# Reordering per-step work on the scalar, vector and GpSimd queues of the pipelined ViT block (patch rounding, weight rounding, value and x2T evacuation)

A Trainium2 kernel in raw Bass, reviewed for correctness before it was run.

## The reference

~~~python
import numpy as np
import jax
import jax.numpy as jnp
def _softmax(x, axis=-1):
    return jax.nn.softmax(x, axis=axis)
def _gelu(x):
    return jax.nn.gelu(x, approximate=True)
def _silu(x):
    return jax.nn.silu(x)
def _sigmoid(x):
    return jax.nn.sigmoid(x)
def _layernorm(x, axis=-1, eps=1e-05):
    m = jnp.mean(x, axis=axis, keepdims=True)
    v = jnp.var(x, axis=axis, keepdims=True)
    return (x - m) / jnp.sqrt(v + eps)
def _scatter_add(tgt, idx, src, axis=0):
    return tgt.at[idx].add(src)
def _segment_sum(src, seg, n):
    return jax.ops.segment_sum(src, seg, n)
kernel_name = 'mk_vit_tower_d1_tok_img1024_r4_75a554'
def setup_inputs(seed: int=0):
    np.random.seed(seed)
    _w = jnp.asarray
    def _rec_inputs():
        import jax
        import jax.numpy as jnp
        _rk = jax.random.key(seed)
        x = -0.00016672 + 0.999947 * jax.random.normal(jax.random.fold_in(_rk, 1), (64, 3, 224, 224), jnp.float32)
        return x
    x = _rec_inputs()
    def _L0_tok_setup():
        import jax, jax.numpy as jnp
        import numpy as np
        P = 16
        DIM = 256
        CH = 3
        H = W_IMG = 96
        BATCH = 64
        PATCH_DIM = CH * P * P
        def positional_embedding(dim):
            d = dim // 2
            w = jnp.power(10000.0 * jnp.ones(d, dtype=jnp.float32), 2.0 * jnp.arange(d, dtype=jnp.float32) / d)
            sin = jnp.sin(w)
            cos = jnp.cos(w)
            return jnp.stack([sin, cos], axis=1).reshape(-1)
        key = jax.random.key(seed)
        k1, k2, k3 = jax.random.split(key, 3)
        x = jax.random.normal(k1, (BATCH, CH, H, W_IMG), dtype=jnp.float32)
        W = jax.random.normal(k2, (DIM, PATCH_DIM), dtype=jnp.float32) * (1.0 / np.sqrt(PATCH_DIM))
        b = jax.random.normal(k3, (DIM,), dtype=jnp.float32) * 0.02
        return {'x': x, 'W': W, 'b': b}
    _L0_tok_all = _L0_tok_setup()
    _L0_tok_in = {k: v for k, v in _L0_tok_all.items() if k in ('W', 'b')}
    del _L0_tok_all
    def _L0_attn_setup():
        import jax, jax.numpy as jnp
        import numpy as np
        D_MODEL = 256
        SCALE = float(np.sqrt(D_MODEL))
        key = jax.random.key(seed)
        k1, k2, k3 = jax.random.split(key, 3)
        input_data = jax.random.normal(k1, (4, 512, D_MODEL), dtype=jnp.float32)
        qk = jax.random.normal(k2, (D_MODEL, D_MODEL), dtype=jnp.float32) / SCALE
        ov = jax.random.normal(k3, (D_MODEL, D_MODEL), dtype=jnp.float32) / SCALE
        return {'input_data': input_data, 'qk': qk, 'ov': ov}
    _L0_attn_all = _L0_attn_setup()
    _L0_attn_in = {k: v for k, v in _L0_attn_all.items() if k in ('qk', 'ov')}
    del _L0_attn_all
    def _L0_ffn_setup():
        import jax, jax.numpy as jnp
        import numpy as np
        DIM = 256
        def _reference_tuple_inner(x, W_r, W_k, W_v, mu_r, mu_k):
            B, T, C = x.shape
            x_prev = jnp.concatenate([jnp.zeros((B, 1, C), x.dtype), x[:, :-1, :]], axis=1)
            xr = mu_r * x + (1.0 - mu_r) * x_prev
            xk = mu_k * x + (1.0 - mu_k) * x_prev
            r = jax.nn.sigmoid(jnp.einsum('btc,dc->btd', xr, W_r))
            k = jnp.einsum('btc,dc->btd', xk, W_k)
            k_act = jnp.square(jax.nn.relu(k))
            out = r * jnp.einsum('btc,dc->btd', k_act, W_v)
            new_state = x[:, -1, :]
            return (out, new_state)
        key = jax.random.key(seed)
        ks = jax.random.split(key, 6)
        B, T, C = (8, 512, DIM)
        x = jax.random.normal(ks[0], (B, T, C), dtype=jnp.float32)
        s = 1.0 / np.sqrt(C)
        W_r = jax.random.uniform(ks[1], (C, C), jnp.float32, -s, s)
        W_k = jax.random.uniform(ks[2], (C, C), jnp.float32, -s, s)
        W_v = jax.random.uniform(ks[3], (C, C), jnp.float32, -s, s)
        mu_r = jax.random.uniform(ks[4], (C,), jnp.float32)
        mu_k = jax.random.uniform(ks[5], (C,), jnp.float32)
        return {'x': x, 'W_r': W_r, 'W_k': W_k, 'W_v': W_v, 'mu_r': mu_r, 'mu_k': mu_k}
    _L0_ffn_all = _L0_ffn_setup()
    _L0_ffn_in = {k: v for k, v in _L0_ffn_all.items() if k in ('W_r', 'W_k', 'W_v', 'mu_r', 'mu_k')}
    del _L0_ffn_all
    return {'x': x, 'L0_tok_W': _L0_tok_in['W'], 'L0_tok_b': _L0_tok_in['b'], 'L0_attn_qk': _L0_attn_in['qk'], 'L0_attn_ov': _L0_attn_in['ov'], 'L0_ffn_W_r': _L0_ffn_in['W_r'], 'L0_ffn_W_k': _L0_ffn_in['W_k'], 'L0_ffn_W_v': _L0_ffn_in['W_v'], 'L0_ffn_mu_r': _L0_ffn_in['mu_r'], 'L0_ffn_mu_k': _L0_ffn_in['mu_k']}
def reference(x, L0_tok_W, L0_tok_b, L0_attn_qk, L0_attn_ov, L0_ffn_W_r, L0_ffn_W_k, L0_ffn_W_v, L0_ffn_mu_r, L0_ffn_mu_k):
    import jax
    import jax.numpy as jnp
    def _L0_tok_ref(x, W, b):
        import jax, jax.numpy as jnp
        import numpy as np
        P = 16
        DIM = 256
        CH = 3
        H = W_IMG = 96
        BATCH = 64
        PATCH_DIM = CH * P * P
        def positional_embedding(dim):
            d = dim // 2
            w = jnp.power(10000.0 * jnp.ones(d, dtype=jnp.float32), 2.0 * jnp.arange(d, dtype=jnp.float32) / d)
            sin = jnp.sin(w)
            cos = jnp.cos(w)
            return jnp.stack([sin, cos], axis=1).reshape(-1)
        n, c, h_full, w_full = x.shape
        h, w = (h_full // P, w_full // P)
        patches = x.reshape(n, c, h, P, w, P)
        patches = patches.transpose(0, 2, 4, 3, 5, 1)
        patches = patches.reshape(n, h * w, P * P * c)
        y = jnp.einsum('npd,ed->npe', patches, W) + b
        pos = positional_embedding(DIM)
        return y + pos
    def _L0_attn_ref(input_data, qk, ov):
        import jax, jax.numpy as jnp
        import numpy as np
        D_MODEL = 256
        SCALE = float(np.sqrt(D_MODEL))
        S = input_data.shape[1]
        scores = jnp.einsum('bsd,de,bte->bst', input_data, qk, input_data) / SCALE
        causal = jnp.tril(jnp.ones((S, S), dtype=bool))
        scores = jnp.where(causal, scores, -jnp.inf)
        attn = jax.nn.softmax(scores, axis=-1)
        return jnp.einsum('bst,btd,de->bse', attn, input_data, ov)
    def _L0_ffn_ref(x, W_r, W_k, W_v, mu_r, mu_k):
        import jax, jax.numpy as jnp
        import numpy as np
        DIM = 256
        def _reference_tuple_inner(x, W_r, W_k, W_v, mu_r, mu_k):
            B, T, C = x.shape
            x_prev = jnp.concatenate([jnp.zeros((B, 1, C), x.dtype), x[:, :-1, :]], axis=1)
            xr = mu_r * x + (1.0 - mu_r) * x_prev
            xk = mu_k * x + (1.0 - mu_k) * x_prev
            r = jax.nn.sigmoid(jnp.einsum('btc,dc->btd', xr, W_r))
            k = jnp.einsum('btc,dc->btd', xk, W_k)
            k_act = jnp.square(jax.nn.relu(k))
            out = r * jnp.einsum('btc,dc->btd', k_act, W_v)
            new_state = x[:, -1, :]
            return (out, new_state)
        return _reference_tuple_inner(x, W_r, W_k, W_v, mu_r, mu_k)[0]
    h = _L0_tok_ref(x, L0_tok_W, L0_tok_b)
    h = h + _L0_attn_ref(_layernorm(h, axis=-1), L0_attn_qk, L0_attn_ov)
    h = h + _L0_ffn_ref(_layernorm(h, axis=-1), L0_ffn_W_r, L0_ffn_W_k, L0_ffn_W_v, L0_ffn_mu_r, L0_ffn_mu_k)
    return h
_drawn_inputs = setup_inputs
def setup_inputs(seed=0):
    import zlib
    import numpy as np
    out = dict(_drawn_inputs(seed))
    spreads = {}
    factors = {'L0_tok_b': 2.85, 'L0_ffn_W_r': 2.709, 'L0_ffn_mu_r': 8.0}
    for name, (base, spread) in spreads.items():
        noise = np.random.default_rng([zlib.crc32(name.encode()), seed]).standard_normal(out[name].shape)
        drawn = base * np.exp(spread * noise) if base else spread * noise
        out[name] = jnp.asarray(drawn.astype(out[name].dtype))
    for name, factor in factors.items():
        out[name] = (out[name] * factor).astype(out[name].dtype)
    return out
~~~

## The kernel before

This version passed the check below.

~~~python
from contextlib import ExitStack
import concourse.bass as bass
from concourse import mybir
import numpy as np
F32 = mybir.dt.float32
F32R = mybir.dt.float32r
ALU = mybir.AluOpType
ACT = mybir.ActivationFunctionType
AX = mybir.AxisListType
N, CH, IMG, PS, D = 64, 3, 224, 16, 256
G = IMG // PS
T = G * G
TT = T // 2
PAIR = 2 * T
DC = D // 128
PIXELS = CH * PS * PS
PC = PIXELS // 128
PG = PC // 2
STEPS = N // 2
SCALE = 1.0 / 16.0
EPS = 1e-5
MASKED = -(2.0 ** 126)
UNROLL = 2
PEELED = 5
LOOPED = (STEPS - 2 - PEELED) // UNROLL * UNROLL
LAST = 3
WARM = {(0, "Z"): 40, (1, "X6"): 10, (2, "X6"): 14, (STEPS, "Y5"): 6, (STEPS, "X6"): 8, (STEPS, "X7"): 6,
        (STEPS, "Y2"): 30, (STEPS, "Y4"): 8, (STEPS + 1, "Y5"): 16, (STEPS + 1, "Y3"): 10}
Z_PLAN = {"X1": [], "Y3r": [(0, range(PC))], "X2": [(1, range(3))], "Y2": [], "X4": [(1, range(3, PC))]}
Z_PLANS = {0: {"X1": [(0, range(PC)), (1, (0,))], "Y3r": [], "X2": [(1, (1, 2))], "Y2": [], "X4": [(1, range(3, PC))]},
           1: {"X1": [(0, range(PC))], "Y3r": [(1, (0,))], "X2": [(1, (1, 2))], "Y2": [], "X4": [(1, range(3, PC))]}}
class At:
    def __init__(self, off, base=None):
        self.off, self.base = off, base
    def __add__(self, k):
        return At(self.off + k, self.base)
    def times(self, k, c=0):
        return k * self.off + c if self.base is None else self.base * k + (k * self.off + c)
def due(count):
    return not isinstance(count, int) or count > 0
def live(s):
    if s.base is not None:
        return True, True, True, True, True
    k = s.off
    return k + 1 < STEPS, k < STEPS, 1 <= k <= STEPS, 2 <= k <= STEPS + 1, 3 <= k <= STEPS + 2
def mixes(X, xr, xk):
    return (xr, xk) if X else (xk, xr)
def block_kernel(nc, x, Wp, b, qk, ov, Wr, Wk, Wv, mu_r, mu_k, pos, out):
    with ExitStack() as ctx:
        def sb(name, shape, dt=F32):
            return ctx.enter_context(nc.sbuf_tensor(name, shape, dt))
        def ps(name):
            return ctx.enter_context(nc.psum_tensor(name, [128, 2, 512], F32))
        def sem(name):
            return ctx.enter_context(nc.semaphore(name))
        ident = sb("ident", [128, 128])
        mask_f = sb("mask_f", [TT, 2, TT])
        ident_r = sb("ident_r", [TT, TT], F32R)
        mask_r = sb("mask_r", [TT, 2, TT], F32R)
        minus_half = sb("minus_half", [TT, 4])
        bias = sb("bias", [128, DC])
        pos_s = sb("pos_s", [128, DC])
        mur = sb("mur", [128, DC])
        muk = sb("muk", [128, DC])
        raw_p = sb("raw_p", [128, PC, D])
        WpH, WpL = sb("WpH", [128, PC, D], F32R), sb("WpL", [128, PC, D], F32R)
        raw = [sb(f"raw_{n}", [128, DC, D]) for n in ("qk", "ov", "Wr", "Wk", "Wv")]
        qkH, qkL = sb("qkH", [128, DC, D], F32R), sb("qkL", [128, DC, D], F32R)
        ovH, ovL = sb("ovH", [128, DC, D], F32R), sb("ovL", [128, DC, D], F32R)
        WrH, WrL = sb("WrH", [128, DC, D], F32R), sb("WrL", [128, DC, D], F32R)
        WkH, WkL = sb("WkH", [128, DC, D], F32R), sb("WkL", [128, DC, D], F32R)
        WvH, WvL = sb("WvH", [128, DC, D], F32R), sb("WvL", [128, DC, D], F32R)
        mix_weights = list(zip(raw, (qkH, ovH, WrH, WkH, WvH), (qkL, ovL, WrL, WkL, WvL)))
        pix = [sb(f"pix{k}", [128, PC, PAIR]) for k in range(2)]
        patH, patL = sb("patH", [128, PC, PAIR], F32R), sb("patL", [128, PC, PAIR], F32R)
        hT = sb("hT", [128, DC, PAIR])
        h = [sb(f"h{k}", [TT, 4, D]) for k in range(2)]
        xn = sb("xn", [TT, 4, D])
        xnTH, xnTL = sb("xnTH", [128, DC, PAIR], F32R), sb("xnTL", [128, DC, PAIR], F32R)
        qH, qL = sb("qH", [128, DC, PAIR], F32R), sb("qL", [128, DC, PAIR], F32R)
        VH, VL = sb("VH", [TT, 4, D], F32R), sb("VL", [TT, 4, D], F32R)
        P = sb("P", [TT, 2, 3 * TT])
        PTH, PTL = sb("PTH", [TT, 2, 3 * TT], F32R), sb("PTL", [TT, 2, 3 * TT], F32R)
        h2 = [sb(f"h2_{k}", [TT, 4, D]) for k in range(2)]
        xn2 = sb("xn2", [TT, 4, D])
        x2T = sb("x2T", [128, DC, 2, T + 1])
        dif = sb("dif", [128, DC, PAIR])
        xr, xk = sb("xr", [128, DC, PAIR]), sb("xk", [128, DC, PAIR])
        xrH, xrL = sb("xrH", [128, DC, PAIR], F32R), sb("xrL", [128, DC, PAIR], F32R)
        xkH, xkL = sb("xkH", [128, DC, PAIR], F32R), sb("xkL", [128, DC, PAIR], F32R)
        kk = sb("kk", [128, DC, PAIR])
        kkH, kkL = sb("kkH", [128, DC, PAIR], F32R), sb("kkL", [128, DC, PAIR], F32R)
        gate = sb("gate", [128, DC, PAIR])
        res = [sb(f"res{k}", [TT, 4, D]) for k in range(2)]
        stat = {v: sb(f"stat{v}", [TT, 4, 6]) for v in "XY"}
        mean_gap = {v: sb(f"mean_gap{v}", [TT, 4]) for v in "XY"}
        neg_mean2 = {v: sb(f"neg_mean2{v}", [TT, 4]) for v in "XY"}
        m2_eps = {v: sb(f"m2_eps{v}", [TT, 4]) for v in "XY"}
        var_eps = {v: sb(f"var_eps{v}", [TT, 4]) for v in "XY"}
        neg_mean = {v: sb(f"neg_mean{v}", [TT, 4]) for v in "XY"}
        rstd = {v: sb(f"rstd{v}", [TT, 4]) for v in "XY"}
        shift = {v: sb(f"shift{v}", [TT, 4]) for v in "XY"}
        neg_max = sb("neg_max", [TT, 2, 2])
        exp_bias = sb("exp_bias", [TT, 2, 2])
        row_sum = sb("row_sum", [TT, 2, 2])
        row_inv = sb("row_inv", [TT, 2, 2])
        psX, psW, psY, psZ = ps("psX"), ps("psW"), ps("psY"), ps("psZ")
        s_wp = [sem(f"wp_loaded{g}") for g in range(PG)]
        s_first = [sem(f"first_pair_loaded{g}") for g in range(PG)]
        s_w = [sem(f"weight_loaded{n}") for n in range(5)]
        s_cols = sem("columns_loaded")
        s_z0 = sem("memsets")
        s_const = sem("pool_constants")
        s_round = sem("ident_and_mask_rounded")
        s_zero = sem("x2T_zeroed")
        s_bias = sem("bias_summed")
        s_wph, s_wpl = sem("wp_high"), sem("wp_low")
        s_wh, s_wl = sem("weights_high"), sem("weights_low")
        s_pix = [sem(f"pix_loaded{k}") for k in range(2)]
        s_zh, s_zl = sem("patches_high"), sem("patches_low")
        s_zl_pool = sem("patches_low_by_pool")
        s_zp, s_ze = sem("embed_pe"), sem("embedded")
        s_x1, s_x2, s_x3, s_x4, s_x5, s_x6, s_x7 = (sem(f"x{k}_pe") for k in range(1, 8))
        s_h = sem("h_in_token_layout")
        s_bn = {v: sem(f"bn{v}") for v in "XY"}
        s_parts = {v: sem(f"variance_parts{v}") for v in "XY"}
        s_var = {v: sem(f"var{v}") for v in "XY"}
        s_rstd = {v: sem(f"rstd_done{v}") for v in "XY"}
        s_shift = {v: sem(f"shift_done{v}") for v in "XY"}
        s_norm = {v: sem(f"normed{v}_by_scalar") for v in "XY"}
        s_norm_dve = {v: sem(f"normed{v}_by_vector") for v in "XY"}
        s_x2h, s_x2l = sem("xnT_high"), sem("xnT_low")
        s_x3h, s_x3l = sem("q_high"), sem("q_low")
        s_vh, s_vl = sem("values_high"), sem("values_low")
        s_max, s_ebias, s_exp, s_inv = (
            sem("neg_max_done"), sem("exp_bias_done"), sem("exp_done"), sem("inverse_done"))
        s_pth, s_ptl = sem("expT_high"), sem("expT_low")
        s_h2 = sem("h2_done")
        s_y2, s_y3r, s_y3k, s_y4, s_y5 = (sem(f"y{k}_pe") for k in ("2", "3r", "3k", "4", "5"))
        s_x2T, s_dif = sem("x2T_done"), sem("dif_done")
        s_xr, s_xk = sem("xr_done"), sem("xk_done")
        s_xrh, s_xkh, s_xrl, s_xkl = sem("xr_high"), sem("xk_high"), sem("xr_low"), sem("xk_low")
        s_tanh, s_relu, s_kk, s_kkh, s_kkl = (
            sem("tanh_done"), sem("relu_done"), sem("square_done"), sem("square_high"), sem("square_low"))
        s_gated, s_sum = sem("gated"), sem("result")
        s_out = [sem(f"stored{k}") for k in range(2)]
        block = ctx.enter_context(nc.Block())
        def schedule(eng, prologue, step):
            prologue()
            for s in range(PEELED):
                step(At(s), s)
            with eng.Fori(0, LOOPED, UNROLL) as base:
                for j in range(UNROLL):
                    step(At(PEELED + j, base), PEELED + j)
            for s in range(PEELED + LOOPED, STEPS + LAST):
                step(At(s), s)
        @block.sync
        def _(sp):
            def prologue():
                for g in range(PG):
                    sp.dma_start(pix[0][:, 2 * g:2 * g + 2, :], x[0, :, 2 * g:2 * g + 2, :]).then_inc(s_first[g], 16)
                sp.wait_ge(s_first[PG - 1], 16)
                sp.dma_start(pix[1][:], x[1]).then_inc(s_pix[1], 16)
            def step(s, k):
                Z, X, U, V, W = live(s)
                w = s + -3
                if s.base is not None or s.off + 2 < STEPS:
                    pair = (s + 2).times(1)
                    if s.base is not None:
                        pair = nc.s_assert_within(pair, 0, STEPS - 1, skip_runtime_bounds_check_because=
                                                  "the loop's last step is STEPS - 3")
                    sp.wait_ge(s_zp, s.times(DC, DC))
                    src = x[bass.ds(pair, 1)].rearrange("n p c t -> p (n c) t")
                    sp.dma_start(pix[k % 2][:], src).then_inc(s_pix[k % 2], 16)
                if W:
                    sp.wait_ge(s_sum, w.times(2, 2))
                    dst = out[bass.ds(w.times(1), 1)].rearrange("w t p d -> p (w t) d")
                    sp.dma_start(dst, res[(k - 3) % 2][:]).then_inc(s_out[(k - 3) % 2], 16)
            schedule(sp, prologue, step)
            for k in range(2):
                sp.wait_ge(s_out[k], 16 * (STEPS // 2))
        @block.gpsimd
        def _(pool):
            def prologue():
                pool.memset(ident[:], 0.0).then_inc(s_z0, 1)
                pool.memset(mask_f[:], 0.0).then_inc(s_z0, 1)
                pool.memset(minus_half[:], -0.5).then_inc(s_const, 1)
                pool.wait_ge(s_z0, 2)
                pool.affine_select(out=ident[:], in_=ident[:], compare_op=ALU.not_equal, fill=1.0,
                                   base=0, pattern=[[-1, 128]], channel_multiplier=1).then_inc(s_const, 1)
                pool.affine_select(out=mask_f[:], in_=mask_f[:], compare_op=ALU.is_ge, fill=MASKED,
                                   base=0, pattern=[[0, 2], [-1, TT]], channel_multiplier=1).then_inc(s_const, 1)
                pool.wait_ge(s_const, 3)
                patches_low(At(0), 0)
            def patches_low(z, k):
                pool.wait_ge(s_zh, z.times(PG, 2))
                pool.tensor_tensor(patL[:, 2:4, :], pix[k % 2][:, 2:4, :], patH[:, 2:4, :].bitcast(F32),
                                   ALU.subtract).then_inc(s_zl_pool, 1)
            def rstd_of(v, a):
                pool.wait_ge(s_var[v], a.times(1, 1))
                pool.tensor_tensor(rstd[v][:], var_eps[v][:], minus_half[:], ALU.pow).then_inc(s_rstd[v], 1)
                pool.wait_ge(s_rstd[v], a.times(1, 1))
                pool.wait_ge(s_parts[v], a.times(5, 5))
                pool.tensor_tensor(shift[v][:], neg_mean[v][:], rstd[v][:], ALU.mult).then_inc(s_shift[v], 1)
            def low(c, full, high, o):
                return pool.tensor_tensor(o[:, c, :], full[:, c, :], high[:, c, :].bitcast(F32), ALU.subtract)
            def step(s, k):
                Z, X, U, V, W = live(s)
                u, v, w, z = s + -1, s + -2, s + -3, s + 1
                if Z and k in Z_PLANS:
                    patches_low(z, k + 1)
                if X:
                    rstd_of("X", s)
                if Z and k not in Z_PLANS:
                    patches_low(z, k + 1)
                if U:
                    rstd_of("Y", u)
                if V and X:
                    for c in range(DC):
                        pool.wait_ge(s_kkh, v.times(DC, c + 1))
                        low(c, kk, kkH, kkL).then_inc(s_kkl, 1)
                if U:
                    for c in range(DC):
                        pool.wait_ge(s_xrh, u.times(DC, c + 1))
                        low(c, xr, xrH, xrL).then_inc(s_xrl, 1)
                if U and X:
                    for c in range(DC):
                        pool.wait_ge(s_xkh, u.times(DC, c + 1))
                        low(c, xk, xkH, xkL).then_inc(s_xkl, 1)
            schedule(pool, prologue, step)
        @block.scalar
        def _(act):
            def copy(o, i):
                return act.activation(o, i, ACT.Copy)
            def patches_high(k, g):
                return copy(patH[:, 2 * g:2 * g + 2, :], pix[k % 2][:, 2 * g:2 * g + 2, :])
            def tokens(z, m):
                read = z.times(2)
                if due(read):
                    act.wait_ge(s_x1, read)
                act.wait_ge(s_zp, z.times(DC, m + 1))
                act.activation(hT[:, m, :], psZ[:, m, 0:PAIR], ACT.Identity, bias=bias[:, m:m + 1]).then_inc(s_ze, 1)
            def normed(v, a, src, dst):
                act.wait_ge(s_shift[v], a.times(1, 1))
                for t in (0, 1):
                    act.activation(dst[:, t, :], src[:, t, :], ACT.Identity,
                                   bias=shift[v][:, t:t + 1], scale=rstd[v][:, t:t + 1]).then_inc(s_norm[v], 1)
            def highs(a, s_src, src, dst, s_done):
                for c in range(DC):
                    act.wait_ge(s_src, a.times(DC, c + 1))
                    copy(dst[:, c, :], src[:, c, 0:PAIR]).then_inc(s_done, 1)
            def weight_high(n):
                act.wait_ge(s_w[n], 16)
                copy(mix_weights[n][1][:], mix_weights[n][0][:]).then_inc(s_wh, 1)
            def prologue():
                for g in range(PG):
                    act.dma_start(raw_p[:, 2 * g:2 * g + 2, :], Wp[:, 2 * g:2 * g + 2, :]).then_inc(s_wp[g], 16)
                for dst, src in ((pos_s, pos), (bias, b), (mur, mu_r), (muk, mu_k)):
                    act.dma_start(dst[:], src).then_inc(s_cols, 16)
                act.wait_ge(s_const, 3)
                copy(ident_r[:], ident[0:TT, 0:TT]).then_inc(s_round, 1)
                copy(mask_r[:], mask_f[:]).then_inc(s_round, 1)
                for g in range(PG):
                    act.wait_ge(s_wp[g], 16)
                    copy(WpH[:, 2 * g:2 * g + 2, :], raw_p[:, 2 * g:2 * g + 2, :]).then_inc(s_wph, 1)
                    act.wait_ge(s_first[g], 16)
                    patches_high(0, g).then_inc(s_zh, 1)
                for n, w in enumerate((qk, ov, Wr, Wk, Wv)):
                    act.dma_start(raw[n][:], w).then_inc(s_w[n], 16)
                act.wait_ge(s_bias, 1)
                for m in range(DC):
                    tokens(At(0), m)
                weight_high(0)
            def step(s, k):
                Z, X, U, V, W = live(s)
                u, v, w, z = s + -1, s + -2, s + -3, s + 1
                def patch_group(g):
                    if Z:
                        if g == 0:
                            act.wait_ge(s_pix[(k + 1) % 2], z.times(8, 8 * ((k + 1) % 2)))
                            act.wait_ge(s_zp, z.times(DC))
                        patches_high(k + 1, g).then_inc(s_zh, 1)
                if k in Z_PLANS:
                    for g in range(PG):
                        patch_group(g)
                if U:
                    for i in range(2):
                        act.wait_ge(s_x6, u.times(2, i + 1))
                        copy(PTH[:, i, :], psW[0:TT, i, 0:3 * TT]).then_inc(s_pth, 1)
                if X:
                    read = s.times(4, -4)
                    if due(read):
                        act.wait_ge(s_h2, read)
                    for j in range(2):
                        act.wait_ge(s_x1, s.times(2, j + 1))
                        copy(h[k % 2][:, 2 * j:2 * j + 2, :],
                             psX[0:TT, j, :].rearrange("p (t d) -> p t d", t=2)).then_inc(s_h, 1)
                if k not in Z_PLANS:
                    patch_group(0)
                    patch_group(1)
                def tanh(bank):
                    for c in range(DC):
                        act.wait_ge(s_y3r, v.times(DC, c + 1))
                        act.activation(gate[:, c, :], bank[:, c, 0:PAIR], ACT.Tanh, scale=0.5).then_inc(s_tanh, 1)
                if V and k != STEPS + 1:
                    tanh(psY)
                if k not in Z_PLANS:
                    patch_group(2)
                if X:
                    normed("X", s, h[k % 2], xn)
                if V:
                    for c in range(DC):
                        act.wait_ge(s_y3k, v.times(DC, c + 1))
                        act.activation(kk[:, c, :], psY[:, c, 0:PAIR], ACT.Relu).then_inc(s_relu, 1)
                if X:
                    highs(s, s_x2, psX, xnTH, s_x2h)
                if V:
                    highs(v, s_kk, kk, kkH, s_kkh)
                if k == STEPS + 1:
                    tanh(psW)
                if U:
                    normed("Y", u, h2[(k - 1) % 2], xn2)
                if Z:
                    tokens(z, 0)
                if X:
                    highs(s, s_x3, psX, qH, s_x3h)
                if k == 0:
                    weight_high(1)
                if X:
                    for i in range(2):
                        act.wait_ge(s_x5, s.times(2, i + 1))
                        copy(VH[:, 2 * i:2 * i + 2, :],
                             psW[0:TT, i, :].rearrange("p (t d) -> p t d", t=2)).then_inc(s_vh, 1)
                if k == 0:
                    for n in range(2, 5):
                        weight_high(n)
                if U:
                    mixed = u.times(DC)
                    if due(mixed):
                        act.wait_ge(s_xk, mixed)
                    else:
                        act.wait_ge(s_zero, 1)
                    for c in range(DC):
                        act.wait_ge(s_y2, u.times(DC, c + 1))
                        copy(x2T[:, c, :, 1:T + 1],
                             psY[:, c, 0:PAIR].rearrange("p (i t) -> p i t", i=2)).then_inc(s_x2T, 1)
                    for mix in mixes(X, (s_xr, xr, xrH, s_xrh), (s_xk, xk, xkH, s_xkh)):
                        highs(u, *mix)
                if X:
                    act.wait_ge(s_ebias, s.times(1, 1))
                    for i in range(2):
                        for q in range(2):
                            lo, hi = (0, TT) if q == 0 else (TT, 3 * TT)
                            act.activation(P[:, i, lo:hi], psX[0:TT, i, lo:hi], ACT.Exp,
                                           bias=exp_bias[:, q, i:i + 1], scale=SCALE,
                                           accum_out=row_sum[:, q, i:i + 1]).then_inc(s_exp, 1)
                if Z:
                    tokens(z, 1)
            schedule(act, prologue, step)
        @block.vector
        def _(dve):
            def low(o, full, high):
                return dve.tensor_tensor(o, full, high.bitcast(F32), ALU.subtract)
            def patches_low(k, g):
                two = slice(2 * g, 2 * g + 2)
                return low(patL[:, two, :], pix[k % 2][:, two, :], patH[:, two, :])
            def statistics(v, a, src):
                for t in range(4):
                    if v == "X":
                        dve.wait_ge(s_h, a.times(2, t // 2 + 1))
                    else:
                        dve.wait_ge(s_h2, a.times(4, t + 1))
                    dve.bn_stats(stat[v][:, t, :], src[:, t, :]).then_inc(s_bn[v], 1)
                mean_e, m2_e, mean_o, m2_o = (stat[v][:, :, j] for j in (1, 2, 4, 5))
                dve.wait_ge(s_bn[v], a.times(4, 4))
                dve.tensor_tensor(mean_gap[v][:], mean_e, mean_o, ALU.subtract).then_inc(s_parts[v], 1)
                dve.scalar_tensor_tensor(neg_mean2[v][:], mean_e, -1.0, mean_o, ALU.mult, ALU.subtract
                                         ).then_inc(s_parts[v], 1)
                dve.scalar_tensor_tensor(m2_eps[v][:], m2_e, D * EPS, m2_o, ALU.add, ALU.add
                                         ).then_inc(s_parts[v], 1)
                dve.wait_ge(s_parts[v], a.times(5, 1))
                dve.scalar_tensor_tensor(mean_gap[v][:], mean_gap[v][:], 0.25, mean_gap[v][:], ALU.mult, ALU.mult
                                         ).then_inc(s_parts[v], 1)
                dve.wait_ge(s_parts[v], a.times(5, 2))
                dve.tensor_scalar_mul(neg_mean[v][:], neg_mean2[v][:], 0.5).then_inc(s_parts[v], 1)
                dve.wait_ge(s_parts[v], a.times(5, 4))
                dve.scalar_tensor_tensor(var_eps[v][:], m2_eps[v][:], 1.0 / D, mean_gap[v][:], ALU.mult, ALU.add
                                         ).then_inc(s_var[v], 1)
            def normed(v, a, src, dst):
                dve.wait_ge(s_shift[v], a.times(1, 1))
                for t in (2, 3):
                    dve.tensor_scalar(dst[:, t, :], src[:, t, :], rstd[v][:, t:t + 1], shift[v][:, t:t + 1],
                                      ALU.mult, ALU.add).then_inc(s_norm_dve[v], 1)
            def lows(a, s_high, src, high, dst, s_done):
                for c in range(DC):
                    dve.wait_ge(s_high, a.times(DC, c + 1))
                    low(dst[:, c, :], src[:, c, 0:PAIR], high[:, c, :]).then_inc(s_done, 1)
            def weight_low(n):
                dve.wait_ge(s_wh, n + 1)
                full, high, lo = mix_weights[n]
                low(lo[:], full[:], high[:]).then_inc(s_wl, 1)
            def prologue():
                dve.memset(x2T[:, :, :, 0:1], 0.0).then_inc(s_zero, 1)
                for g in range(PG):
                    two = slice(2 * g, 2 * g + 2)
                    dve.wait_ge(s_wph, g + 1)
                    low(WpL[:, two, :], raw_p[:, two, :], WpH[:, two, :]).then_inc(s_wpl, 1)
                    if g != 1:
                        dve.wait_ge(s_zh, g + 1)
                        patches_low(0, g).then_inc(s_zl, 1)
                dve.wait_ge(s_cols, 16 * 4)
                dve.tensor_tensor(bias[:], bias[:], pos_s[:], ALU.add).then_inc(s_bias, 1)
                weight_low(0)
            def step(s, k):
                Z, X, U, V, W = live(s)
                u, v, w, z = s + -1, s + -2, s + -3, s + 1
                def gated():
                    for c in range(DC):
                        if k == STEPS + 1:
                            dve.wait_ge(s_tanh, v.times(DC, c + 1))
                        dve.wait_ge(s_y4, v.times(DC, c + 1))
                        dve.scalar_tensor_tensor(gate[:, c, :], gate[:, c, :], 1.0, psY[:, c, 0:PAIR],
                                                 ALU.add, ALU.mult).then_inc(s_gated, 1)
                def patch_group(g):
                    if Z:
                        dve.wait_ge(s_zh, z.times(PG, g + 1))
                        patches_low(k + 1, g).then_inc(s_zl, 1)
                if k in Z_PLANS:
                    patch_group(0)
                    patch_group(2)
                if U:
                    for i in range(2):
                        dve.wait_ge(s_pth, u.times(2, i + 1))
                        low(PTL[:, i, :], psW[0:TT, i, 0:3 * TT], PTH[:, i, :]).then_inc(s_ptl, 1)
                if W:
                    stored = w.times(8, -8 * ((k - 3) % 2))
                    if due(stored):
                        dve.wait_ge(s_out[(k - 3) % 2], stored)
                    for j in range(2):
                        two = slice(2 * j, 2 * j + 2)
                        dve.wait_ge(s_y5, w.times(2, j + 1))
                        dve.scalar_tensor_tensor(res[(k - 3) % 2][:, two, :],
                                                 psY[0:TT, j, :].rearrange("p (t d) -> p t d", t=2), 0.5,
                                                 h2[(k - 3) % 2][:, two, :], ALU.mult, ALU.add).then_inc(s_sum, 1)
                if k not in Z_PLANS:
                    patch_group(0)
                if X:
                    statistics("X", s, h[k % 2])
                if k not in Z_PLANS:
                    patch_group(2)
                if X:
                    normed("X", s, h[k % 2], xn)
                if U:
                    read = u.times(2, -2)
                    if due(read):
                        dve.wait_ge(s_sum, read)
                    if due(u.times(4)):
                        dve.wait_ge(s_h2, u.times(4))
                    dve.wait_ge(s_exp, u.times(4, 4))
                    dve.reciprocal(row_inv[:], row_sum[:]).then_inc(s_inv, 1)
                    dve.wait_ge(s_inv, u.times(1, 1))
                    for t in range(4):
                        i, q = t // 2, t % 2
                        dve.wait_ge(s_x7, u.times(2, i + 1))
                        dve.scalar_tensor_tensor(h2[(k - 1) % 2][:, t, :], psW[0:TT, i, q * D:(q + 1) * D],
                                                 row_inv[:, q, i:i + 1], h[(k - 1) % 2][:, t, :],
                                                 ALU.mult, ALU.add).then_inc(s_h2, 1)
                    statistics("Y", u, h2[(k - 1) % 2])
                if X and not Z:
                    lows(s, s_x2h, psX, xnTH, xnTL, s_x2l)
                if V:
                    for c in range(DC):
                        dve.wait_ge(s_relu, v.times(DC, c + 1))
                        dve.tensor_tensor(kk[:, c, :], psY[:, c, 0:PAIR], kk[:, c, :], ALU.mult).then_inc(s_kk, 1)
                if V and not X:
                    for c in range(DC):
                        dve.wait_ge(s_kkh, v.times(DC, c + 1))
                        low(kkL[:, c, :], kk[:, c, :], kkH[:, c, :]).then_inc(s_kkl, 1)
                if X and Z:
                    lows(s, s_x2h, psX, xnTH, xnTL, s_x2l)
                if U:
                    normed("Y", u, h2[(k - 1) % 2], xn2)
                if X:
                    lows(s, s_x3h, psX, qH, qL, s_x3l)
                if k == 0:
                    for n in range(1, 5):
                        weight_low(n)
                def mixed(c, mu, o):
                    return dve.scalar_tensor_tensor(o[:, c, :].rearrange("p (i t) -> p i t", i=2),
                                                    dif[:, c, :].rearrange("p (i t) -> p i t", i=2),
                                                    mu[:, c:c + 1], x2T[:, c, :, 0:T], ALU.mult, ALU.add)
                if U:
                    if due(u.times(DC)):
                        dve.wait_ge(s_xk, u.times(DC))
                    for c in range(DC):
                        dve.wait_ge(s_x2T, u.times(DC, c + 1))
                        dve.tensor_tensor(dif[:, c, :].rearrange("p (i t) -> p i t", i=2),
                                          x2T[:, c, :, 1:T + 1], x2T[:, c, :, 0:T], ALU.subtract).then_inc(s_dif, 1)
                    if due(u.times(DC)):
                        dve.wait_ge(s_xrl, u.times(DC))
                        dve.wait_ge(s_xkl, u.times(DC))
                    for mu, o, s_done in mixes(X, (mur, xr, s_xr), (muk, xk, s_xk)):
                        for c in range(DC):
                            dve.wait_ge(s_dif, u.times(DC, c + 1))
                            mixed(c, mu, o).then_inc(s_done, 1)
                if U and not X:
                    for c in range(DC):
                        dve.wait_ge(s_xkh, u.times(DC, c + 1))
                        low(xkL[:, c, :], xk[:, c, :], xkH[:, c, :]).then_inc(s_xkl, 1)
                if X:
                    dve.wait_ge(s_x4, s.times(2, 2))
                    for q in range(2):
                        lo, hi = (0, TT) if q == 0 else (TT, 3 * TT)
                        dve.tensor_reduce(neg_max[:, q, :], psX[0:TT, :, lo:hi], axis=AX.X, op=ALU.max,
                                          negate=True).then_inc(s_max, 1)
                    dve.wait_ge(s_max, s.times(2, 2))
                    dve.tensor_scalar_mul(exp_bias[:], neg_max[:], SCALE).then_inc(s_ebias, 1)
                if X and not Z:
                    gated()
                if X:
                    for i in range(2):
                        two = slice(2 * i, 2 * i + 2)
                        dve.wait_ge(s_vh, s.times(2, i + 1))
                        low(VL[:, two, :], psW[0:TT, i, :].rearrange("p (t d) -> p t d", t=2), VH[:, two, :]
                            ).then_inc(s_vl, 1)
                if V and Z or V and not X:
                    gated()
            schedule(dve, prologue, step)
        @block.tensor
        def _(pe):
            def three_pass(o, left, right, first=True, last=True):
                (lh, ll), (rh, rl) = left, right
                pe.matmul(o, lh, rh, start=first, stop=False)
                pe.matmul(o, lh, rl, start=False, stop=False)
                return pe.matmul(o, ll, rh, start=False, stop=last)
            def to_d(a, o, weights, data, s_ready, s_done):
                (wh, wl), (dh, dl) = weights, data
                for m in range(DC):
                    e = slice(m * 128, (m + 1) * 128)
                    for c in range(DC):
                        if m == 0:
                            pe.wait_ge(s_ready, a.times(DC, c + 1))
                        mm = three_pass(o[:, m, 0:PAIR], (wh[:, c, e], wl[:, c, e]), (dh[:, c, :], dl[:, c, :]),
                                        c == 0, c == DC - 1)
                    mm.then_inc(s_done, 1)
            def to_tokens(a, o, weights, data, s_ready, s_done):
                (wh, wl), (dh, dl) = weights, data
                for t in range(4):
                    ts = slice(t * TT, (t + 1) * TT)
                    for c in range(DC):
                        if t == 0:
                            pe.wait_ge(s_ready, a.times(DC, c + 1))
                        mm = three_pass(o[0:TT, t // 2, (t % 2) * D:(t % 2 + 1) * D], (dh[:, c, ts], dl[:, c, ts]),
                                        (wh[:, c, :], wl[:, c, :]), c == 0, c == DC - 1)
                    if t % 2 == 1:
                        mm.then_inc(s_done, 1)
            def turned(o, src, s_done):
                for c in range(DC):
                    for t in range(4):
                        mm = pe.transpose(o[:, c, t * TT:(t + 1) * TT], src[:, t, c * 128:(c + 1) * 128],
                                          ident[0:TT, 0:TT])
                    mm.then_inc(s_done, 1)
            def turned_back(o, src, s_done):
                for t in range(4):
                    for c in range(DC):
                        mm = pe.transpose(o[0:TT, t // 2, (t % 2) * D + c * 128:(t % 2) * D + (c + 1) * 128],
                                          src[:, c, t * TT:(t + 1) * TT], ident[:])
                    if t % 2 == 1:
                        mm.then_inc(s_done, 1)
            def embed(z, m, chunks):
                e = slice(m * 128, (m + 1) * 128)
                for c in chunks:
                    if c == 0:
                        left = z.times(DC, m - 1)
                        if due(left):
                            pe.wait_ge(s_ze, left)
                    if m == 0 and c in (0, 4):
                        pe.wait_ge(s_zl, z.times(2, c // 4 + 1))
                    if m == 0 and c == 2:
                        pe.wait_ge(s_zl_pool, z.times(1, 1))
                    mm = three_pass(psZ[:, m, 0:PAIR], (WpH[:, c, e], WpL[:, c, e]),
                                    (patH[:, c, :], patL[:, c, :]), c == 0, c == PC - 1)
                    if c == PC - 1:
                        mm.then_inc(s_zp, 1)
            def keep_warm(k, phase):
                bank = psW if 0 < k < STEPS else psZ
                for _ in range(WARM.get((k, phase), 0)):
                    pe.transpose(bank[:, 0, 0:128], ident[:], ident[:])
            def prologue():
                pe.wait_ge(s_const, 3)
                keep_warm(0, "Z")
                for g in range(PG):
                    pe.wait_ge(s_wpl, g + 1)
                    for m in range(DC):
                        embed(At(0), m, (2 * g, 2 * g + 1))
            def step(s, k):
                Z, X, U, V, W = live(s)
                u, v, w, z = s + -1, s + -2, s + -3, s + 1
                def embeds_after(phase):
                    if Z:
                        for m, chunks in Z_PLANS.get(k, Z_PLAN)[phase]:
                            embed(z, m, chunks)
                def y5():
                    pe.wait_ge(s_gated, w.times(DC, DC))
                    turned_back(psY, gate, s_y5)
                if W and not X:
                    keep_warm(k, "Y5")
                    y5()
                if U:
                    pe.wait_ge(s_vl, u.times(2, 2))
                    keep_warm(k, "X6")
                    for i in range(2):
                        pe.wait_ge(s_exp, u.times(4, 2 * i + 2))
                        for j in range(3):
                            mm = pe.transpose(psW[0:TT, i, j * TT:(j + 1) * TT], P[:, i, j * TT:(j + 1) * TT],
                                              ident[0:TT, 0:TT])
                        mm.then_inc(s_x6, 1)
                if X:
                    pe.wait_ge(s_ze, s.times(DC, DC))
                    if due(s.times(4)):
                        pe.wait_ge(s_exp, s.times(4))
                    turned_back(psX, hT, s_x1)
                embeds_after("X1")
                if W and X:
                    y5()
                if k == 1:
                    pe.wait_ge(s_wl, 5)
                if U:
                    keep_warm(k, "X7")
                    pe.wait_ge(s_ptl, u.times(2, 2))
                    for i in range(2):
                        for q in range(2):
                            for j in range(q + 1):
                                b = slice((q + j) * TT, (q + j + 1) * TT)
                                mm = three_pass(psW[0:TT, i, q * D:(q + 1) * D], (PTH[:, i, b], PTL[:, i, b]),
                                                (VH[:, 2 * i + j, :], VL[:, 2 * i + j, :]), j == 0, j == q)
                        mm.then_inc(s_x7, 1)
                if V and k != STEPS + 1:
                    if due(v.times(2)):
                        pe.wait_ge(s_sum, v.times(2))
                    to_d(v, psY, (WrH, WrL), (xrH, xrL), s_xrl, s_y3r)
                embeds_after("Y3r")
                if V:
                    keep_warm(k, "Y3")
                    if k != STEPS + 1:
                        pe.wait_ge(s_tanh, v.times(2, 2))
                    else:
                        pe.wait_ge(s_sum, v.times(2))
                    to_d(v, psY, (WkH, WkL), (xkH, xkL), s_xkl, s_y3k)
                if k == STEPS + 1:
                    pe.wait_ge(s_h2, 4 * STEPS)
                    to_d(v, psW, (WrH, WrL), (xrH, xrL), s_xrl, s_y3r)
                if X:
                    pe.wait_ge(s_norm["X"], s.times(2, 2))
                    pe.wait_ge(s_norm_dve["X"], s.times(2, 2))
                    turned(psX, xn, s_x2)
                embeds_after("X2")
                if X:
                    if k == 0:
                        pe.wait_ge(s_wl, 1)
                    to_d(s, psX, (qkH, qkL), (xnTH, xnTL), s_x2l, s_x3)
                if U:
                    keep_warm(k, "Y2")
                    pe.wait_ge(s_norm["Y"], u.times(2, 2))
                    pe.wait_ge(s_norm_dve["Y"], u.times(2, 2))
                    if V:
                        pe.wait_ge(s_kk, v.times(2, 2))
                    turned(psY, xn2, s_y2)
                embeds_after("Y2")
                if X:
                    if k == 0:
                        pe.wait_ge(s_wl, 2)
                    if U:
                        pe.wait_ge(s_h2, u.times(4, 4))
                    to_tokens(s, psW, (ovH, ovL), (xnTH, xnTL), s_x2l, s_x5)
                if X:
                    if k == 0:
                        pe.wait_ge(s_round, 2)
                    pe.wait_ge(s_x3l, s.times(DC, DC))
                    for i in range(2):
                        for q in range(2):
                            qs = slice(i * T + q * TT, i * T + (q + 1) * TT)
                            ks = slice(i * T, i * T + (q + 1) * TT)
                            o = psX[0:TT, i, (0 if q == 0 else TT):(TT if q == 0 else 3 * TT)]
                            for c in range(DC):
                                three_pass(o, (qH[:, c, qs], qL[:, c, qs]), (xnTH[:, c, ks], xnTL[:, c, ks]),
                                           q == 0 and c == 0, False)
                        last_keys = psX[0:TT, i, 0:4 * TT].rearrange("p (q t) -> p q t", q=2)[:, :, 0:TT]
                        pe.matmul(last_keys, ident_r[:], mask_r[:], start=False, stop=True).then_inc(s_x4, 1)
                embeds_after("X4")
                if V:
                    keep_warm(k, "Y4")
                    if U:
                        pe.wait_ge(s_x2T, u.times(DC, DC))
                    to_d(v, psY, (WvH, WvL), (kkH, kkL), s_kkl, s_y4)
            schedule(pe, prologue, step)
def position_columns():
    d = D // 2
    e = np.float32(2.0) * np.arange(d, dtype=np.float32) / np.float32(d)
    w = np.power(10000.0, e.astype(np.float64)).astype(np.float32).astype(np.float64)
    pos = np.stack([np.sin(w), np.cos(w)], axis=1).reshape(-1).astype(np.float32)
    return np.ascontiguousarray(pos.reshape(DC, 128).T)
def patches_of(x):
    p = x.reshape(STEPS, 2, CH, G, PS, G, PS).transpose(0, 2, 4, 6, 1, 3, 5).reshape(STEPS, PC, 128, PAIR)
    return np.ascontiguousarray(p.transpose(0, 2, 1, 3))
def chunked(w):
    return np.ascontiguousarray(w.reshape(-1, 128, w.shape[1]).transpose(1, 0, 2))
_INS = ["x", "L0_tok_W", "L0_tok_b", "L0_attn_qk", "L0_attn_ov", "L0_ffn_W_r", "L0_ffn_W_k", "L0_ffn_W_v",
        "L0_ffn_mu_r", "L0_ffn_mu_k"]
def kernel(**inputs):
    import concourse.bacc as bacc
    from concourse.bass_utils import run_bass_kernel_spmd
    nc = bacc.Bacc("TRN2", target_bir_lowering=False, num_devices=1)
    arrays = {f"in_{name}": np.asarray(inputs[name]) for name in _INS}
    arrays["in_x"] = patches_of(arrays["in_x"])
    w = arrays["in_L0_tok_W"].reshape(D, PS, PS, CH).transpose(3, 1, 2, 0).reshape(PIXELS, D)
    arrays["in_L0_tok_W"] = chunked(w)
    for name in ("L0_attn_qk", "L0_attn_ov"):
        arrays[f"in_{name}"] = chunked(arrays[f"in_{name}"])
    for name in ("L0_ffn_W_r", "L0_ffn_W_k", "L0_ffn_W_v"):
        arrays[f"in_{name}"] = chunked(arrays[f"in_{name}"].T)
    for name in ("L0_tok_b", "L0_ffn_mu_r", "L0_ffn_mu_k"):
        arrays[f"in_{name}"] = np.ascontiguousarray(arrays[f"in_{name}"].reshape(DC, 128).T)
    arrays["in_pos"] = position_columns()
    args = [nc.dram_tensor(n, a.shape, mybir.dt.from_np(a.dtype), kind="ExternalInput").ap()
            for n, a in arrays.items()]
    args.append(nc.dram_tensor("out", (STEPS, 4, TT, D), F32, kind="ExternalOutput").ap())
    block_kernel(nc, *args)
    r = run_bass_kernel_spmd(nc, [arrays], core_ids=[0])
    return r.results[0]["out"].reshape(N, T, D)
~~~

## The change

The change reorders work inside each pipeline step without altering the arithmetic. The patch split for the next pair is issued in one run on the scalar, vector and GpSimd queues. The scalar engine now evacuates `x2T` before the attention values, so the vector engine can begin the token-shift mixes sooner. The vector engine forms `VL` before the row maxima, which frees `psW` earlier, and the step-0 weight rounding is rearranged around these moves.

~~~diff
--- before.py
+++ after.py
@@ -206,14 +206,12 @@
                 return pool.tensor_tensor(o[:, c, :], full[:, c, :], high[:, c, :].bitcast(F32), ALU.subtract)
             def step(s, k):
                 Z, X, U, V, W = live(s)
                 u, v, w, z = s + -1, s + -2, s + -3, s + 1
-                if Z and k in Z_PLANS:
+                if Z:
                     patches_low(z, k + 1)
                 if X:
                     rstd_of("X", s)
-                if Z and k not in Z_PLANS:
-                    patches_low(z, k + 1)
                 if U:
                     rstd_of("Y", u)
                 if V and X:
                     for c in range(DC):
@@ -295,18 +293,16 @@
                         act.wait_ge(s_x1, s.times(2, j + 1))
                         copy(h[k % 2][:, 2 * j:2 * j + 2, :],
                              psX[0:TT, j, :].rearrange("p (t d) -> p t d", t=2)).then_inc(s_h, 1)
                 if k not in Z_PLANS:
-                    patch_group(0)
-                    patch_group(1)
+                    for g in range(PG):
+                        patch_group(g)
                 def tanh(bank):
                     for c in range(DC):
                         act.wait_ge(s_y3r, v.times(DC, c + 1))
                         act.activation(gate[:, c, :], bank[:, c, 0:PAIR], ACT.Tanh, scale=0.5).then_inc(s_tanh, 1)
                 if V and k != STEPS + 1:
                     tanh(psY)
-                if k not in Z_PLANS:
-                    patch_group(2)
                 if X:
                     normed("X", s, h[k % 2], xn)
                 if V:
                     for c in range(DC):
@@ -324,15 +320,8 @@
                     tokens(z, 0)
                 if X:
                     highs(s, s_x3, psX, qH, s_x3h)
                 if k == 0:
-                    weight_high(1)
-                if X:
-                    for i in range(2):
-                        act.wait_ge(s_x5, s.times(2, i + 1))
-                        copy(VH[:, 2 * i:2 * i + 2, :],
-                             psW[0:TT, i, :].rearrange("p (t d) -> p t d", t=2)).then_inc(s_vh, 1)
-                if k == 0:
                     for n in range(2, 5):
                         weight_high(n)
                 if U:
                     mixed = u.times(DC)
@@ -343,8 +332,16 @@
                     for c in range(DC):
                         act.wait_ge(s_y2, u.times(DC, c + 1))
                         copy(x2T[:, c, :, 1:T + 1],
                              psY[:, c, 0:PAIR].rearrange("p (i t) -> p i t", i=2)).then_inc(s_x2T, 1)
+                if k == 0:
+                    weight_high(1)
+                if X:
+                    for i in range(2):
+                        act.wait_ge(s_x5, s.times(2, i + 1))
+                        copy(VH[:, 2 * i:2 * i + 2, :],
+                             psW[0:TT, i, :].rearrange("p (t d) -> p t d", t=2)).then_inc(s_vh, 1)
+                if U:
                     for mix in mixes(X, (s_xr, xr, xrH, s_xrh), (s_xk, xk, xkH, s_xkh)):
                         highs(u, *mix)
                 if X:
                     act.wait_ge(s_ebias, s.times(1, 1))
@@ -443,12 +440,11 @@
                                                  psY[0:TT, j, :].rearrange("p (t d) -> p t d", t=2), 0.5,
                                                  h2[(k - 3) % 2][:, two, :], ALU.mult, ALU.add).then_inc(s_sum, 1)
                 if k not in Z_PLANS:
                     patch_group(0)
+                    patch_group(2)
                 if X:
                     statistics("X", s, h[k % 2])
-                if k not in Z_PLANS:
-                    patch_group(2)
                 if X:
                     normed("X", s, h[k % 2], xn)
                 if U:
                     read = u.times(2, -2)
@@ -507,8 +503,14 @@
                     for c in range(DC):
                         dve.wait_ge(s_xkh, u.times(DC, c + 1))
                         low(xkL[:, c, :], xk[:, c, :], xkH[:, c, :]).then_inc(s_xkl, 1)
                 if X:
+                    for i in range(2):
+                        two = slice(2 * i, 2 * i + 2)
+                        dve.wait_ge(s_vh, s.times(2, i + 1))
+                        low(VL[:, two, :], psW[0:TT, i, :].rearrange("p (t d) -> p t d", t=2), VH[:, two, :]
+                            ).then_inc(s_vl, 1)
+                if X:
                     dve.wait_ge(s_x4, s.times(2, 2))
                     for q in range(2):
                         lo, hi = (0, TT) if q == 0 else (TT, 3 * TT)
                         dve.tensor_reduce(neg_max[:, q, :], psX[0:TT, :, lo:hi], axis=AX.X, op=ALU.max,
@@ -516,14 +518,8 @@
                     dve.wait_ge(s_max, s.times(2, 2))
                     dve.tensor_scalar_mul(exp_bias[:], neg_max[:], SCALE).then_inc(s_ebias, 1)
                 if X and not Z:
                     gated()
-                if X:
-                    for i in range(2):
-                        two = slice(2 * i, 2 * i + 2)
-                        dve.wait_ge(s_vh, s.times(2, i + 1))
-                        low(VL[:, two, :], psW[0:TT, i, :].rearrange("p (t d) -> p t d", t=2), VH[:, two, :]
-                            ).then_inc(s_vl, 1)
                 if V and Z or V and not X:
                     gated()
             schedule(dve, prologue, step)
         @block.tensor
~~~

## The check

The check is the build for the chip, then a run in the instruction-level simulator with its race detector on. The run must end, and the outputs must be finite and agree with the reference within bounds. The ways it can end:

A. it passes
B. a data race: two accesses to the same memory (SBUF, PSUM or DRAM) that nothing orders, a PSUM bank conflict among them
C. a semaphore race: a wait that different increments can meet, or an increment or clear that is not ordered with a wait and can change what the wait sees
D. deadlock or hang: instructions wait on each other for ever, whether the build finds the cycle, the simulator stops, or the run times out
E. NaN or inf turns up in an output or on the way
F. wrong values: finite, but they differ from the reference by more than the check allows
G. a read of memory that was never written or still holds another tile's data, or an access out of bounds
H. the build refuses the kernel: no space, an operand or instruction that the hardware rules do not allow, or a check of the builder such as low-precision accumulation
I. the chip stops the program with an error

## The review, before the run

**Weight rounding at step 0 (least trusted).** `weight_high(n)` waits for `s_w[n]`, writes the high half and increments the shared counter `s_wh`. The consumer is `weight_low(n)`, which does `dve.wait_ge(s_wh, n + 1)`. That threshold assumes the increments arrive in the order 0, 1, 2, 3, 4.

The prologue still issues `weight_high(0)`. At k == 0 the scalar queue now runs `for n in range(2, 5): weight_high(n)` first and `weight_high(1)` afterwards. The order of increments is therefore 0, 2, 3, 4, 1, while the vector engine still runs `for n in range(1, 5): weight_low(n)`.

- `s_wh` = 2 means `qkH` and `WrH` are done. `weight_low(1)` passes here and reads `raw[1]` and `ovH`.
- `s_wh` = 3 means `WkH` is done. `weight_low(2)` needs `WrH`, which is safe.
- `s_wh` = 4 means `WvH` is done. `weight_low(3)` needs `WkH`, which is safe.
- `s_wh` = 5 means `ovH` is done. `weight_low(4)` needs `WvH`, which is safe.

Only n = 1 breaks.

- The vector read of `ovH` is unordered with the scalar write of `ovH`.
- The vector read of `raw[1]` has no wait on `s_w[1]` in front of it. The only wait on `s_w[1]` is inside `weight_high(1)`, which has not run. Waiting on `s_w[2]` covers the earlier DMA on the same queue here, because both use all 16 engines and the Trainium skill's page "DMA: Bandwidth & Descriptors" says each engine's semaphore increment lands only after every earlier write from that engine.
- The tensor engine's `pe.wait_ge(s_wl, 2)` before `to_tokens(s, psW, (ovH, ovL), ...)` inherits the hole. It orders PE after `weight_low(1)`, not after the write of `ovH`.

**Timing of that hole.** The vector engine trails the scalar engine by about one operation through the `qH`/`qL` pair. It should be parked on `s_wh >= 2` or arrive close to it. Two more [128, 512] copies stand between that increment and the start of `weight_high(1)`, so `ovH` is probably still unwritten when it is read. NaN is then also possible in `ovL`. The missing order exists whatever the timing.

**Semaphore shape.** Every `s_wh` increment comes from the scalar engine in program order, so this is not competing increments. The count is well defined but stands for the wrong buffer.

**Patch split for k >= 2.** GpSimd `patches_low` waits for `s_zh >= 3z + 2`. The scalar engine issues those groups after the `h` copies and before it needs `s_shift`, so no cycle forms. Reuse of `patH` and `patL` is covered by `act.wait_ge(s_zp, z.times(DC))`, since PE's embeds waited on both `s_zl` and `s_zl_pool`. Per-step totals stay at 3 for `s_zh`, 2 for `s_zl` and 1 for `s_zl_pool`.

**Vector patch groups before `statistics`.** They need `s_zh` up to 3z + 3, all issued before the scalar engine's `tanh`. The scalar `tanh` waits on `s_y3r`, and PE's Y3r waits on `s_sum`, which the vector engine raises before the patch groups. This is safe.

**`x2T` before `VH`.** PE raises `s_y2` before `s_x5`, so the scalar waits now follow PE order. The `s_xk` guard on rewriting `x2T` is unchanged. The `highs(u, *mix)` calls still follow both.

**`VL` before the maxima.** PE issues X5 before X4, and `VL` depends only on `s_vh`. The previous `VL` reader, X7, precedes X5 in PE order. X6 still waits for `s_vl`. Scalar and vector reads of `psW` touch different banks when they overlap, because each `i` is its own bank with its own `s_vh` count.

**Loop counts, shapes, dtypes and numerics.** No increment was added or removed, so the bounds inside `Fori` hold. Operands and expressions are unchanged.

**Deadlock.** At step 0 `s_wh` still reaches 5, `s_wl` reaches 5, and `s_x5` and `s_vh` follow. No wait is unreachable.

The first expected report is the unordered access around `weight_low(1)`. The alternative is the unwritten `ovH` being noticed first as a NaN or an uninitialised read.

Chances: A 1%, B 77%, C 2%, D 1%, E 7%, F 2%, G 9%, H 0.5%, I 0.5%.

Forecast: B

## The result

The version read memory that it had not written, or went out of bounds.

~~~text
RuntimeError: Attempt to read data for sbuf tensor ovH (id: 25) accessed memory that's uninitialized
~~~

## The repair

A later version passed the same check. Against the failing version:

~~~diff
--- before.py
+++ after.py
@@ -321,7 +321,7 @@
                 if X:
                     highs(s, s_x3, psX, qH, s_x3h)
                 if k == 0:
-                    for n in range(2, 5):
+                    for n in range(1, 5):
                         weight_high(n)
                 if U:
                     mixed = u.times(DC)
@@ -333,8 +333,6 @@
                         act.wait_ge(s_y2, u.times(DC, c + 1))
                         copy(x2T[:, c, :, 1:T + 1],
                              psY[:, c, 0:PAIR].rearrange("p (i t) -> p i t", i=2)).then_inc(s_x2T, 1)
-                if k == 0:
-                    weight_high(1)
                 if X:
                     for i in range(2):
                         act.wait_ge(s_x5, s.times(2, i + 1))
~~~

## Which parts matter

Each of these was run through the same check:

- only the part of the repair at lines 324 to 324 (from `for n in range(2, 5):`) of the failing version: failed with a data race ("RaceCondition: Single-core race (core 0) / WRITE(ovH) without proper synchronization with prior op WRITE(ovH) which is Activation instruction #36, but this WRITE is only synchronized with Activation instructions through #32. / Prior Instruction I-478 : ACT Activation wait:S[weight_loaded1]>=16 out=[dt.float32r@ovH_set:[[512, 128], [1, 512]]] in=[dt.float32@raw_ov_set:[[512, 128], [1, 512]], 0, 1, 0] func=ActivationFunctionType.Copy  update:S[weights_high]++1")
- only the part of the repair at lines 336 to 337 (from `if k == 0:`) of the failing version: read memory that it had not written, or went out of bounds, as before

## Why

**The fault.** `weight_high(n)` fills the high half of weight n and increments one counter, `s_wh`, shared by all five weights. The vector engine's `weight_low(n)` trusts that counter by position: `dve.wait_ge(s_wh, n + 1)`. This is correct only if the scalar engine rounds the weights in the order 0, 1, 2, 3, 4.

The prologue issues `weight_high(0)`. At k == 0 the changed scalar queue runs `for n in range(2, 5):` first, and `weight_high(1)` after that loop. U is false at k == 0, so the `x2T` block between them is empty. The order of increments is therefore 0, 2, 3, 4, 1:

- count 1: `qkH` written
- count 2: `WrH` written
- count 3: `WkH` written
- count 4: `WvH` written
- count 5: `ovH` written

The vector engine still runs `for n in range(1, 5):`, starting with `weight_low(1)`. Its wait is `s_wh >= 2`, which `qkH` and `WrH` satisfy. It then reads `ovH`, whose only writer, `weight_high(1)`, is still behind the copies of weights 3 and 4. This gives the message that `ovH` was read while uninitialized.

The message does not name the reader, but the code does. The only other reader of `ovH` is PE in `to_tokens(s, psW, (ovH, ovL), ...)`. It sits behind `pe.wait_ge(s_wl, 2)`, whose second count comes from `weight_low(1)`. So `weight_low(1)` reads first.

The thresholds for n = 2, 3 and 4 still cover their own buffers, because each of those weights moved one place earlier in the count.

**The repair.** Line 324, `for n in range(1, 5):`, restores the order 0 to 4, so count n + 1 again means that buffer n is written. This is a real cure: the wait now implies the write it stands for. The same order also restores the wait on `s_w[1]` in front of the vector engine's read of `raw[1]`.

The run with line 324 alone no longer reports the uninitialized read. It fails because the later `weight_high(1)` is still there. `ovH` is then written twice, and the detector reports the second write as unordered with the first, whose listed instruction waits on `S[weight_loaded1]>=16`. Two writes of one buffer in one scalar queue are not ordered for the checker without a wait that covers the first or an explicit drain between them.

Deleting lines 336 to 337 removes that duplicate. The deletion alone fails as before, since `weight_low(1)` still passes on the counts of weights 0 and 2. In that form `ovH` is never written and `s_wh` stops at 4. `weight_low(4)`, which waits for 5, could then never pass (not run that far). Both parts are needed: line 324 cures the fault, and the deletion keeps the cure from writing `ovH` twice.

**What has nothing to do with it.** The repaired version passes with the other moves in place: the patch groups issued together, `x2T` before `VH`, and `VL` before the row maxima.

**What is not settled.** The vector engine's read of `raw[1]` was without a wait on `s_w[1]` in the failing version. No run reports it.

## On a chip

It would very likely do harm on a chip: by the code, `weight_low(1)` can subtract whatever SBUF held in place of `ovH`, and the wrong `ovL` then serves every step's value product, most likely giving wrong attention output with no error raised. How often the vector engine would win the race there is not shown. The Trainium skill's page "Trainium Architecture — The Big Picture" states that engines run in parallel and synchronise only through semaphores, and here the semaphore count no longer covers the buffer.

## The review in hindsight

The review found the cause exactly: the order 0, 2, 3, 4, 1 against `wait_ge(s_wh, n + 1)`, with n = 1 the only broken case. It chose the wrong letter.

The step that went wrong is "The first expected report is the unordered access around `weight_low(1)`." It assumed, without checking, that the race detector would speak before the read check. Its own timing paragraph pointed the other way: "`ovH` is probably still unwritten when it is read."

The code showed more. `ovH` has a single writer in the whole program, and that writer comes after the increment that releases the reader, with two further copies in between. When the early read runs, there is no earlier write of `ovH` for it to conflict with, and the bytes have never held data. That points to an uninitialised read as the first report.

## What to carry to other kernels

When several compute writes issued on one engine's queue increment one counter and consumers wait for fixed counts, the count stands for an order of production. After any move of a producer, write out the new order and check which buffer each threshold now covers. Where the moved producer is the only writer of a buffer and its reader is released early, an uninitialised read may be reported before any race, as it was here. When a call is moved back, delete the copy it replaces: a second write of the same buffer on the same engine was itself reported as a race.
